# A change to a kernel

A Trainium2 kernel in raw Bass for eight cores. Each change is traced through the code before it is run; then its result is given, and at the end why.

## The inputs

From the reference program:

~~~python
kernel_name = 'mk_hybrid_d1_jaxref_1024_564f90'
~~~

The reference program's inputs, by name, type and shape, before any split over the cores:

~~~text
L0_attn_a_x: float32 [8, 4096, 1024]
L0_attn_a_Wq: float32 [2048, 1024]
L0_attn_a_Wkv_down: float32 [64, 1024]
L0_attn_a_Wk_up: float32 [2048, 64]
L0_attn_a_Wv_up: float32 [2048, 64]
L0_attn_a_Wo: float32 [1024, 2048]
L0_attn_b_q_w: float32 [1024, 1024]
L0_attn_b_q_b: float32 [1024]
L0_attn_b_k_w: float32 [1024, 1024]
L0_attn_b_k_b: float32 [1024]
L0_attn_b_v_w: float32 [1024, 1024]
L0_attn_b_v_b: float32 [1024]
L0_attn_b_out_w: float32 [1024, 1024]
L0_attn_b_out_b: float32 [1024]
L0_attn_b_proj: float32 [256, 64]
L0_attn_b_gamma: float32 [1024]
L0_attn_b_beta: float32 [1024]
L0_ffn_router_indices: int32 [2048, 2]
L0_ffn_routing_weights: float32 [2048, 8]
L0_ffn_gate_up_proj: float32 [8, 1024, 2048]
L0_ffn_gate_up_proj_bias: float32 [8, 2048]
L0_ffn_down_proj: float32 [8, 1024, 1024]
L0_ffn_down_proj_bias: float32 [8, 1024]
~~~

## The kernel

This version passes the check below. Parts that the changes do not touch are left out, as marked.

~~~python
import numpy as np
from contextlib import ExitStack
import concourse.bass as bass
import concourse.mybir as mybir
from concourse.bass_utils import run_bass_kernel_spmd
F32 = mybir.dt.float32
F16 = mybir.dt.float16
I32 = mybir.dt.int32
AX = mybir.AxisListType.X
AF = mybir.ActivationFunctionType
OP = mybir.AluOpType
NCORES = 8
T = 4096
D = 1024
NT = T // 128
A_HEADS = 8
B_HEADS = 16
LN2_EPS = 1e-6
LN_EPS = 1e-5
RSQRT_SEED = 0x5F3759DF
# ... lines 21 to 26 stand in the diff
    ntok, topk = ri.shape
    groups, rows, picks = [], [], []
    for e in range(N_EXP):
        toks = [t for t in range(ntok) if any(int(ri[t, j]) == e for j in range(topk))]
# ... lines 31 to 46 stand in the diff
    GT, groups = rt["GT"], rt["groups"]
    din = lambda n, sh, dt=F32: nc.dram_tensor(n, sh, dt, kind="ExternalInput").ap()
    x_in = din("x", [T, D])
    Wq = din("Wq", [2048, D])
    Wkv = din("Wkv", [64, D])
    Wku = din("Wku", [2048, 64])
    Wvu = din("Wvu", [2048, 64])
    Wo = din("Wo", [D, 2048])
    qw = din("qw", [D, D]); kw = din("kw", [D, D]); vw = din("vw", [D, D]); ow = din("ow", [D, D])
    qbcol = din("qbcol", [128, 8]); kbcol = din("kbcol", [128, 8]); vbcol = din("vbcol", [128, 8])
    ob_rep = din("ob_rep", [128, D])
    gam_rep = din("gam_rep", [128, D]); bet_rep = din("bet_rep", [128, D])
    proj4 = din("proj4", [128, 256])
    W1p = din("W1p", [N_EXP, D, 2048])
    W2 = din("W2", [N_EXP, D, D])
    b1cols = din("b1cols", [128, 16 * N_EXP])
# ... lines 63 to 69 stand in the diff
    xres = dsc("xres", [T, D])
    xnd = dsc("xnd", [2048, D], F16)
    W1c = dsc("W1c", [N_EXP * 1024, 2048], F16)
    W2c = dsc("W2c", [N_EXP * 1024, 1024], F16)
    Bc = dsc("Bc", [4 * 1024, 1024], F16)
    es = ExitStack()
    with es:
        A1 = es.enter_context(nc.sbuf_tensor("A1", [128, 32768], F16))
        A2 = es.enter_context(nc.sbuf_tensor("A2", [128, 24576], F16))
        A3 = es.enter_context(nc.sbuf_tensor("A3", [128, 40960], F16))
        id_sb = es.enter_context(nc.sbuf_tensor("id_sb", [128, 128], F16))
        tri_sb = es.enter_context(nc.sbuf_tensor("tri_sb", [128, 128], F16))
        A4 = es.enter_context(nc.sbuf_tensor("A4", [128, 6656], F16))
        projT2 = es.enter_context(nc.sbuf_tensor("projT2", [128, 256], F16))
        neghalf = es.enter_context(nc.sbuf_tensor("neghalf", [128, 256], F16))
        ones = es.enter_context(nc.sbuf_tensor("ones", [128, 64], F16))
# ... lines 86 to 93 stand in the diff
        rs_a = es.enter_context(nc.sbuf_tensor("rs_a", [128, 2 * 4 * 3], F32))
        scp = [es.enter_context(nc.psum_tensor(f"sc{i}", [128, 1024], F32)) for i in range(2)]
        pv = [es.enter_context(nc.psum_tensor(f"pv{i}", [128, 512], F32)) for i in range(4)]
        pb = [scp[0].ap()[:, 0:512], scp[0].ap()[:, 512:1024], scp[1].ap()[:, 0:512], scp[1].ap()[:, 512:1024],
              pv[0].ap(), pv[1].ap()]
        pt = [pv[2].ap().bitcast(F16), pv[3].ap().bitcast(F16)]
        def v1(ar, c0, cols):
            return ar.ap()[:, c0:c0 + cols]
        def vf(ar, c0, cols_f32):
            return ar.ap().bitcast(F32)[:, c0 // 2:c0 // 2 + cols_f32]
        XT = [[v1(A1, g * 4096 + kc * 512, 512) for kc in range(8)] for g in range(8)]
# ... lines 105 to 129 left out
        aTB = [v1(A1, 16512 + i * 4096, 4096) for i in range(2)]
        stf = [vf(A1, 24704 + j * 520, 260) for j in range(8)]
        st16b = [v1(A1, 28864 + j * 260, 260) for j in range(8)]
        st16r = [v1(A1, 30944 + i * 260, 260) for i in range(2)]
        att = [v1(A1, 31984, 512), v1(A4, 2048, 512)]
        MVB = vf(A1, 32496, 64)
# ... lines 136 to 142 stand in the diff
        vwB = [v1(A2, c * 1024, 1024) for c in range(8)]
        owB = [v1(A2, 8192 + c * 1024, 1024) for c in range(8)]
        gmrf = vf(A2, 16384, 1024)
        btrf = vf(A2, 18432, 1024)
        obrf = vf(A2, 20480, 1024)
        atmB = v1(A2, 22528, 1024)
        atoB = v1(A2, 23552, 512)
        qpT = [v1(A3, i * 2048, 2048) for i in range(2)]
        kpT = [v1(A3, 4096 + i * 2048, 2048) for i in range(2)]
        kpN = [v1(A3, 8192 + i * 2048, 2048) for i in range(2)]
        linB = [[v1(A3, 12288 + (i * 4 + w) * 512, 512) for w in range(2)] for i in range(2)]
        sqB = [[v1(A3, 12288 + (i * 4 + 2 + w) * 512, 512) for w in range(2)] for i in range(2)]
        qwB = [v1(A3, 16384 + c * 1024, 1024) for c in range(8)]
# ... lines 156 to 172 stand in the diff
        sS = [vf(A1, 28800 + i * 1024, 512) for i in range(2)]
        sems = {}
        def S(name):
            if name not in sems:
# ... lines 177 to 187 stand in the diff
        NPAIR = A_HEADS // 2
        NIT = NPAIR * 8
        NPRE = NG + 8 + 2 * NPAIR
        def rows_before(g):
            return 1 + 4 * (g + 1) + max(g - 2, 0)
# ... lines 193 to 223 left out
        NSLOT = 64
        NCH = NSLOT + 8
# ... lines 226 to 233 left out
        for _s in range(NCH):
# ... lines 235 to 249 left out
            if _s + 1 < NSLOT:
                BF += [("f", 6 * (_s + 1) + _i) for _i in range(6)]
        BG_AT = {u: n for n, u in enumerate(BG)}
        BF_AT = {u: n for n, u in enumerate(BF)}
        def norms_of(s):
# ... lines 255 to 261 stand in the diff
            v.tensor_scalar(tt.bitcast(I32), vv.bitcast(I32), 1, None, OP.arith_shift_right).then_inc(S(sem), 1)
            v.wait_ge(S(sem), m + 1)
            v.tensor_scalar(yy.bitcast(I32), tt.bitcast(I32), -1, RSQRT_SEED, OP.mult, OP.add
                            ).then_inc(S(sem), 1)
            v.wait_ge(S(sem), m + 2)
            for r in range(3):
                v.tensor_tensor(tt, yy, yy, OP.mult).then_inc(S(sem), 1)
                v.wait_ge(S(sem), m + 3 * r + 3)
                v.scalar_tensor_tensor(tt, tt, -0.5, vv, OP.mult, OP.mult).then_inc(S(sem), 1)
                v.wait_ge(S(sem), m + 3 * r + 4)
                if r < 2:
                    v.scalar_tensor_tensor(yy, tt, 1.5, yy, OP.add, OP.mult).then_inc(S(sem), 1)
                    v.wait_ge(S(sem), m + 3 * r + 5)
# ... lines 275 to 288 left out
        def gp_rows_ready(g, p):
# ... lines 290 to 293 left out
            if p == 1:
                g.wait_ge(S("b_v"), 2 * NT)
        def gp_rows_in(g, p, u0, u1):
            for u in range(u0, min(u1, GT)):
                if u >= NX:
                    g.wait_ge(S("f_tr"), p * GT + u - NX + 1)
                g.indirect_dma_start(xgS[u % NX], None, xnd, bass.IndirectOffsetOnAxis(idxT.ap()[:, u:u + 1], 0)
                                     ).then_inc(S(f"d_gx{u % NX}"), 16)
        def gp_sums_in(g, p, gi):
            acc = xres if p == 0 else out
# ... lines 304 to 321 stand in the diff
            acc = xres if p == 0 else out
            e, tile0, tiles, n = groups[gi]
# ... lines 324 to 339 stand in the diff
            for dst, w in ((kust, Wku), (vust, Wvu)):
                g.dma_start(out=dst.rearrange("p (c w) -> p c w", c=16),
                            in_=w.rearrange("(c p) w -> c p w", p=128).transpose([1, 0, 2])
                            ).then_inc(S("d_kv"), 16)
            for c in range(16):
                g.dma_start(out=wq_stage[c], in_=Wq[c * 128:(c + 1) * 128, :]).then_inc(S("d_wq"), 16)
            g.wait_ge(S("xb"), NT)
# ... lines 347 to 349 left out
            def root(vv, c0, c1, n):
                yy, tt = yyP[:, c0:c1], ttP[:, c0:c1]
# ... lines 352 to 354 left out
                for r in range(3):
                    g.tensor_tensor(tt, yy, yy, OP.mult).then_inc(S("p_nr"), 1)
                    g.wait_ge(S("p_nr"), 12 * n + 4 * r + 2)
                    g.tensor_tensor(tt, tt, vv, OP.mult).then_inc(S("p_nr"), 1)
                    g.wait_ge(S("p_nr"), 12 * n + 4 * r + 3)
                    g.tensor_scalar(tt, tt, -0.5, 1.5, OP.mult, OP.add).then_inc(S("p_nr"), 1)
                    g.wait_ge(S("p_nr"), 12 * n + 4 * r + 4)
                    if r < 2:
                        g.tensor_tensor(yy, yy, tt, OP.mult).then_inc(S("p_nr"), 1)
                        g.wait_ge(S("p_nr"), 12 * n + 4 * r + 5)
            def rows_root(i):
                g.wait_ge(S("r_ag"), i + 1)
                g.tensor_scalar(vvP[:, 0:1], mvR[:, 1:2], LN_EPS, None, OP.add).then_inc(S("p_vv"), 1)
# ... lines 368 to 373 left out
            for e in range(N_EXP):
                if e >= 2:
                    g.wait_ge(S(f"d_cast{e % 2}"), 96 * (e // 2))
                for dst, src, parts in ((W1c, W1p, 4), (W2c, W2, 2)):
                    rows = D // parts
                    for q in range(parts):
# ... lines 380 to 385 left out
                        g.dma_start(out=dst[e * D + q * rows:e * D + (q + 1) * rows, :],
                                    in_=src[e, q * rows:(q + 1) * rows, :]).then_inc(S(f"d_cast{e % 2}"), 16)
# ... lines 388 to 396 left out
            def prep(i):
                x, r = xoB[i % 3], RB[i % 2]
                g.wait_ge(S(f"d_bo{i % 3}"), 16 * (i // 3 + 1))
                g.wait_ge(S("b_rs"), i + 1)
                if i >= 2:
                    g.wait_ge(S("b_fin"), i - 1)
                g.tensor_scalar(r, x, MVB[:, 2 * i:2 * i + 1], RSB[:, i:i + 1], OP.subtract, OP.mult
                                ).then_inc(S("b_pa"), 1)
                g.wait_ge(S("b_pa"), i + 1)
# ... lines 406 to 416 stand in the diff
                    xin, xout = norms_of(s)
                    lanes = [i for i in range(2) if (xin, xout)[i] is not None]
                    if not lanes:
                        continue
                    c0, c1 = lanes[0], lanes[-1] + 1
                    for i in lanes:
                        if i == 0:
                            g.wait_ge(S("b_agi"), xin + 1)
                            g.tensor_scalar(vvP[:, 0:1], MVB[:, 2 * xin + 1:2 * xin + 2], LN_EPS, None, OP.add
                                            ).then_inc(S("p_vv"), 1)
                        else:
                            g.wait_ge(S("b_ago"), xout + 1)
                            g.tensor_scalar(vvP[:, 1:2], mvO[:, 1:2], LN2_EPS, None, OP.add).then_inc(S("p_vv"), 1)
# ... lines 430 to 433 left out
                    if xin is not None:
                        g.tensor_tensor(RSB[:, xin:xin + 1], yyP[:, 0:1], ttP[:, 0:1], OP.mult).then_inc(S("b_rs"), 1)
                    if xout is not None:
                        if xout > 0:
                            g.wait_ge(S("b_fin"), xout)
                        g.tensor_tensor(rsO, yyP[:, 1:2], ttP[:, 1:2], OP.mult).then_inc(S("b_ro"), 1)
                elif s >= 10 and (s - 10) // 2 < 16:
                    k = (s - 10) // 2
                    g.wait_ge(S("r_ag"), 16 + k + 1)
                    if n > 0 and norms_of(s - 1)[0] is not None:
                        g.wait_ge(S("b_rs"), norms_of(s - 1)[0] + 1)
                    g.tensor_scalar(vvP[:, 0:1], mvR[:, 1:2], LN_EPS, None, OP.add).then_inc(S("p_vv"), 1)
# ... lines 446 to 449 left out
                    g.wait_ge(S("r_xn"), 16 + k)
                    g.tensor_tensor(rsR, yyP[:, 0:1], ttP[:, 0:1], OP.mult).then_inc(S("r_rs"), 1)
            gp_ffn(g, 1)
        def sp_w1(s, p, g, q):
            sl, e = (g + 1) % 2, groups[g][0]
# ... lines 455 to 461 stand in the diff
        def sp_w2(s, p, g):
            e = groups[g][0]
# ... lines 464 to 483 stand in the diff
            s.wait_ge(S("f_tr"), GT)
# ... lines 485 to 499 stand in the diff
                    for q in range(4):
                        sp_w1(s, p, g + 2, q)
                    sp_w2(s, p, g + 2)
# ... lines 503 to 521 stand in the diff
                if i >= 8:
                    s.wait_ge(S("xb"), i - 7)
                s.dma_start(out=xt_n[i % 8], in_=x_in[i * 128:(i + 1) * 128, :]).then_inc(S(f"d_xg{i // 4 % 2}"), 16)
            s.wait_ge(S("pre_pe"), NPRE)
            for i in range(NT + 3):
                if i < NT:
                    if i >= 4:
                        s.wait_ge(S(f"d_st{i % 4}"), 16 * (i // 4))
# ... lines 530 to 540 left out
                if i >= 3:
                    k = i - 3
                    s.wait_ge(S("fil_ev"), FG_AT[("o", k, 1)] + 1)
                    s.dma_start(out=xres[k * 128:(k + 1) * 128, :], in_=xr_n[k % 4]).then_inc(S(f"d_st{k % 4}"), 16)
                    if k < 16:
                        s.wait_ge(S("r_xn"), k + 1)
                        s.dma_start(out=xnd[k * 128:(k + 1) * 128, :], in_=xnB[k % 2]).then_inc(S(f"d_xn{k % 2}"), 16)
            for g in range(min(2, NGRP)):
                sp_b2(s, 0, g)
            for q in range(4):
                s.wait_ge(S(f"d_st{q}"), 16 * 8)
            if NGRP > 1:
                for q in range(2):
                    sp_w1(s, 0, 1, q)
                sp_w2(s, 0, 1)
            sp_ffn(s, 0)
            def xo_in(i):
                if i >= 3:
# ... lines 559 to 571 stand in the diff
                    if i < NT:
                        sp_xi(s, i)
                    if k >= 0:
                        s.wait_ge(S("b_fin"), k + 1)
                        s.dma_start(out=out[k * 128:(k + 1) * 128, :], in_=xoB[k % 3]).then_inc(S(f"d_bst{k % 3}"), 16)
                elif sl >= 11:
                    k = (sl - 11) // 2
                    if k < 16:
                        s.wait_ge(S("r_xn"), 16 + k + 1)
                        s.dma_start(out=xnd[k * 128:(k + 1) * 128, :], in_=xnB[1]).then_inc(S(f"d_xn{k % 2}"), 16)
                    if k + 3 < NT:
                        xo_in(k + 3)
                if sl == NSLOT - 1:
                    s.wait_ge(S("b_qk"), 2 * NSLOT)
                    for q in range(4):
                        sp_w1(s, 1, 0, q)
# ... lines 588 to 604 stand in the diff
                s.wait_ge(S(f"d_bst{q}"), 16 * n_of(q, 3, NT))
            sp_ffn(s, 1)
        def b_bank(t, use):
            n = BG_AT[use]
# ... lines 609 to 642 left out
        def pe_b_v(t, n):
            i, half = n // 2, n % 2
# ... lines 645 to 647 left out
            for kc in range(8):
                mm = t.matmul(bank, xt[:, kc * 512 + (i % 4) * 128:kc * 512 + (i % 4) * 128 + 128],
                              vwB[kc][:, half * 512:(half + 1) * 512], start=(kc == 0), stop=(kc == 7))
            mm.then_inc(S("b_v"), 1)
        def pe_b_qk(t, s, w):
# ... lines 653 to 655 left out
            for kc in range(8):
                mm = t.matmul(bank, (qwB, kwB)[w][kc][:, j * 128:(j + 1) * 128],
                              XTB[b % 2][:, kc * 512:(kc + 1) * 512], start=(kc == 0), stop=(kc == 7))
            mm.then_inc(S("b_qk"), 1)
        def pe_b_feat(t, s, f):
# ... lines 661 to 665 left out
            if f < 4:
# ... lines 667 to 670 left out
                for h in range(2):
                    mm = t.matmul(pair[:, h * 512:(h + 1) * 512], neghalf.ap()[h * 64:(h + 1) * 64, 0:128],
                                  sq[h * 64:(h + 1) * 64, :], start=False, stop=True)
            else:
                for tt in range(2):
                    c0 = ((f - 4) * 2 + tt) * 128
# ... lines 677 to 680 left out
                    for h in range(2):
                        o = h * 512 + tt * 256
                        mm = t.matmul(pair[:, o:o + 256], sq[h * 64:(h + 1) * 64, c0:c0 + 128],
                                      neghalf.ap()[h * 64:(h + 1) * 64, :], start=False, stop=True)
            mm.then_inc(S("b_ft"), 1)
        def pe_b_at(t, s):
            t.wait_ge(S("b_exp"), 6 * s + 4)
            pair = b_pair(t, ("at", s))
            for c in range(4):
                for h in range(2):
                    for mc in range(2):
                        o = mc * 1024 + h * 512 + c * 128
                        mm = t.matmul(pair[:, (c * 2 + h) * 128:(c * 2 + h + 1) * 128], kpT[s % 2][:, o:o + 128],
                                      qpT[s % 2][:, o:o + 128], start=(mc == 0), stop=(mc == 1))
            mm.then_inc(S("b_at"), 1)
        def pe_b_ato(t, s):
            t.wait_ge(S("b_exp"), 6 * s + 4)
            bank = b_bank(t, ("t", s))
            for p in range(2):
                for h in range(2):
                    for mc in range(2):
                        o = mc * 1024 + h * 512 + p * 256
                        mm = t.matmul(bank[:, (p * 2 + h) * 128:(p * 2 + h + 1) * 128], kpT[s % 2][:, o:o + 128],
                                      qpT[s % 2][:, o + 128:o + 256], start=(mc == 0), stop=(mc == 1))
            mm.then_inc(S("b_tt"), 1)
        def pe_b_step(t, s, p):
# ... lines 707 to 709 left out
            if p == 0 or b < 7:
# ... lines 711 to 713 left out
                for h in range(2):
                    for mc in range(2):
                        for c in (2 * p, 2 * p + 1):
                            v0 = c * 1040 + (2 * j + h) * 65
                            o = h * 1024 + c * 256 + mc * 128
                            mm = t.matmul(pv[3].ap()[:, (h * 2 + mc) * 65:(h * 2 + mc + 1) * 65],
# ... lines 720 to 734 left out
            for c in (2 * p, 2 * p + 1):
                for h in range(2):
# ... lines 737 to 745 left out
                    for i, (lhs, rhs) in enumerate(parts):
                        mm = t.matmul(pv[2].ap()[:, o:o + 65], lhs, rhs, start=(i == 0), stop=(i == len(parts) - 1))
# ... lines 748 to 754 left out
        def pe_b_out(t, n):
            i, half = n // 2, n % 2
# ... lines 757 to 759 left out
            for j in range(8):
                o = j * 512 + (i % 4) * 128
                mm = t.matmul(bank, aTB[b % 2][:, o:o + 128], owB[j][:, half * 512:(half + 1) * 512],
                              start=(j == 0), stop=(j == 7))
            mm.then_inc(S("b_o"), 1)
        def pe_ffn_rows_in(t, p, g):
            for u in range(groups[g][1], groups[g][1] + groups[g][2]):
                t.wait_ge(S(f"d_gx{u % NX}"), 16 * (p * n_of(u % NX, NX, GT) + u // NX + 1))
                if p * GT + u >= 2:
                    t.wait_ge(S("f_tev"), p * GT + u - 1)
# ... lines 770 to 774 left out
        def pe_ffn(t, p):
            for g, (e, tile0, tiles, n) in enumerate(groups):
                sl = (g + 1) % 2
                t.wait_ge(S(f"d_w1{sl}"), 64 * (p * n_of((sl + 1) % 2, 2, NGRP) + g // 2 + 1))
                t.wait_ge(S("f_tev"), p * GT + tile0 + tiles)
                for j in range(8):
                    q = p * NJ + 8 * g + j
                    if p == 1 and g == 0 and NSLOT - 7 + j < 2 * NT:
                        pe_b_out(t, NSLOT - 7 + j)
                    for half in range(2):
# ... lines 785 to 792 stand in the diff
                    pe_ffn_rows_in(t, p, g + 1)
                t.wait_ge(S(f"d_w2{g % 2}"), 16 * (p * n_of(g % 2, 2, NGRP) + g // 2 + 1))
                t.wait_ge(S("f_i"), p * NJ + 8 * (g + 1))
                if p == 1 and g == 0:
                    t.wait_ge(S("b_res"), 2 * NT)
                for tt in range(tiles):
                    m = min(128, n - tt * 128)
                    for half in range(2):
                        x = p * ND + 2 * (tile0 + tt) + half
                        if x >= 2:
# ... lines 803 to 809 stand in the diff
            t.wait_ge(S("d_bv"), 32)
            for i in range(4):
                pe_b_x(t, i)
                pe_b_v(t, 2 * i)
# ... lines 814 to 821 left out
            for half in range(2):
                bank = b_bank(t, ("b", half))
                for kc in range(8):
                    mm = t.matmul(bank, vbx[:, kc * 128:(kc + 1) * 128], owB[kc][:, half * 512:(half + 1) * 512],
                                  start=(kc == 0), stop=(kc == 7))
                mm.then_inc(S("b_ob"), 1)
# ... lines 828 to 867 left out
        def pe_program(t):
# ... lines 869 to 887 left out
            def latent(g, n):
                t.wait_ge(S("ptn_ev"), rows_before(g))
                bank = pre_fill(t, n)
                for kc in range(8):
                    mm = t.matmul(bank, wkv2[:, kc * 128:(kc + 1) * 128], XT[g][kc],
# ... lines 893 to 902 left out
            for g in range(NG + 2):
# ... lines 904 to 911 left out
                if g == 4:
                    t.wait_ge(S("d_wq"), 256)
                    for kc in range(8):
                        bank = pre_fill(t, n)
                        for h in range(A_HEADS):
                            for m in range(2):
                                mm = t.matmul(bank[:, h * 64:(h + 1) * 64],
# ... lines 919 to 924 left out
                    for qb in range(2):
                        for j in range(NPAIR):
                            bank = pre_fill(t, n)
                            for kc in range(8):
                                mm = t.matmul(bank, GTh[kc][:, j * 128:(j + 1) * 128], XT[qb][kc],
# ... lines 930 to 935 left out
            def scores(x):
# ... lines 937 to 942 left out
                for hh in range(2):
                    r0 = hh * 64
                    mm = t.matmul(scp[x % 2].ap()[:, hh * 512:(hh + 1) * 512],
# ... lines 946 to 948 left out
            def piece(group, i):
# ... lines 950 to 954 left out
                if kind == "q":
                    mm = t.matmul(bank, GTh[i][:, b * 128:(b + 1) * 128], XT[a][i], start=(i == 0), stop=(i == 7))
                elif kind == "w":
                    t.wait_ge(S("d_wo"), 128)
                    for rr in range(8):
                        mm = t.transpose(bank.bitcast(F16)[:, rr * 128:(rr + 1) * 128],
                                         wo_stage[rr][:, a * 128:(a + 1) * 128], id_sb.ap())
                elif kind == "m":
# ... lines 963 to 966 left out
                    mm = t.matmul(bank[hh * 64:(hh + 1) * 64, :], vust[:, c * 64:(c + 1) * 64],
# ... lines 968 to 1069 left out
        def act_b_exp(a, s, f):
# ... lines 1071 to 1077 left out
            if f < 4:
                dst = (qpT if f < 2 else kpT)[s % 2][:, (f % 2) * 1024:(f % 2 + 1) * 1024]
            else:
                dst = kpN[s % 2].rearrange("p (h x) -> p h x", h=2)[:, :, (f - 4) * 512:(f - 3) * 512]
                src = src.rearrange("p (h x) -> p h x", h=2)
# ... lines 1083 to 1088 left out
        def act_b_state(a, s, p):
# ... lines 1090 to 1093 left out
            if p == 1:
                a.wait_ge(S("b_num"), 2 * s + 1)
                dst = st16b[j]
            else:
                if s >= 2:
                    a.wait_ge(S("b_num"), 2 * s - 2)
                dst = st16r[s % 2]
# ... lines 1101 to 1202 left out
        def dve_ffn(v, p):
            v.wait_ge(S("d_b1"), 16 * (p + 1))
            up = b1c.rearrange("p (e x) -> p e x", e=N_EXP)[:, :, 8:16]
            v.tensor_scalar(up, up, 1.0, None, OP.add).then_inc(S("f_b1"), 1)
            v.wait_ge(S("f_b1"), p + 1)
            for g, (e, tile0, tiles, n) in enumerate(groups):
                if g >= 2:
                    v.wait_ge(S("f_dn"), p * ND + 2 * (groups[g - 2][1] + groups[g - 2][2]))
                for j in range(9):
                    q = p * NJ + 8 * g + j
                    if j < 8:
# ... lines 1214 to 1217 left out
                        v.tensor_scalar(gS[q % 2][:, 0:n], scp[q % 2].ap()[:, 0:n],
                                        b1c[:, bg:bg + 1], 7.0, OP.add, OP.min).then_inc(S("f_g"), 1)
                        v.wait_ge(S("f_up"), q + 1)
                        v.tensor_scalar(uS[q % 2][:, 0:n], scp[q % 2].ap()[:, 512:512 + n],
                                        b1c[:, bu:bu + 1], 8.0, OP.add, OP.min).then_inc(S("f_u"), 1)
                    if j > 0:
                        v.wait_ge(S("f_s"), q)
                        z = sS[(q - 1) % 2][:, 0:n]
                        v.tensor_tensor(z, gS[(q - 1) % 2][:, 0:n], z, OP.mult).then_inc(S("f_t"), 1)
                        v.wait_ge(S("f_t"), q)
                        v.wait_ge(S("f_u"), q)
                        v.scalar_tensor_tensor(ITT[g % 2][:, (j - 1) * 512:(j - 1) * 512 + n],
                                               uS[(q - 1) % 2][:, 0:n], -6.0, z, OP.max, OP.mult
                                               ).then_inc(S("f_i"), 1)
                    if p == 1 and g == 0:
                        dve_b_slot(v, NSLOT + 1 + j)
                v.wait_ge(S(f"d_b2{g % 2}"), 16 * (p * n_of(g % 2, 2, NGRP) + g // 2 + 1))
                for tt in range(tiles):
# ... lines 1236 to 1242 stand in the diff
                        x = xaS[tt][0:m, half * 512:(half + 1) * 512]
                        v.wait_ge(S("f_dn"), p * ND + 2 * u + half + 1)
                        v.scalar_tensor_tensor(x, pv[half].ap()[0:m, :], w, x, OP.mult, OP.add
                                               ).then_inc(S("f_dev"), 1)
        def dve_b_stats(v, src, bn, mv, sem, ag, n):
            for half in range(2):
                op = v.bn_stats(bn[:, half * 6:half * 6 + 6], src[:, half * 512:(half + 1) * 512])
            op.then_inc(S(sem), 1)
            v.wait_ge(S(sem), n)
# ... lines 1252 to 1258 stand in the diff
                v.wait_ge(S("b_ro"), i)
            dve_b_stats(v, RB[i % 2], bnO, mvO, "b_bno", "b_ago", i + 1)
        def dve_b_apply(v, i):
# ... lines 1262 to 1277 stand in the diff
            v.scalar_tensor_tensor(r, r, mvO[:, 0:1], gmrf, OP.subtract, OP.mult).then_inc(S("b_gm"), 1)
        def dve_b_final(v, i):
            r, x = RB[i % 2], xoB[i % 3]
            v.wait_ge(S("b_gm"), i + 1)
            v.wait_ge(S("b_ro"), i + 1)
            v.wait_ge(S("b_pr"), i + 1)
            v.scalar_tensor_tensor(x, r, rsO, x, OP.mult, OP.add).then_inc(S("b_fin"), 1)
# ... lines 1285 to 1287 left out
        def dve_b_rows_out(v, i):
            v.wait_ge(S("r_rs"), 16 + i + 1)
            v.wait_ge(S(f"d_xn{(i + 1) % 2}"), 16 * (8 + (i + 1) // 2))
            v.tensor_scalar(xnB[1], xoB[i % 3], mvR[:, 0:1], rsR, OP.subtract, OP.mult).then_inc(S("r_xn"), 1)
        def dve_b_lin(v, s, w):
            v.wait_ge(S("b_qk"), 2 * s + w + 1)
            if s >= 2:
                v.wait_ge(S("b_ft"), 6 * (s - 2) + (2 if w == 0 else 6))
            v.tensor_scalar(linB[s % 2][w], pv[BG_AT[("qk"[w], s)] % 2].ap(), 0.125,
                            (qb8, kb8)[w].ap()[:, s % 8:s % 8 + 1], OP.mult, OP.add).then_inc(S("b_lin"), 1)
        def dve_b_mask(v, s):
            v.wait_ge(S("b_at"), s + 1)
            if s >= 1:
                v.wait_ge(S("b_num"), 2 * s)
            v.tensor_tensor(atmB.rearrange("p (x w) -> p x w", x=8),
                            scp[BF_AT[("at", s)] % 2].ap().rearrange("p (x w) -> p x w", x=8),
                            tri_sb.ap().unsqueeze(1).to_broadcast([128, 8, 128]), OP.mult).then_inc(S("b_atm"), 1)
# ... lines 1305 to 1325 left out
        def dve_b_res(v, n):
            i, half = n // 2, n % 2
# ... lines 1328 to 1331 left out
        def dve_b_slot(v, s):
            live, proj, odd = s < NSLOT, s + 2 < NSLOT, s % 2 == 1
            tile, rows = norms_of(s - (1 - s % 2))
            done = (s - 10) // 2 if not odd and 10 <= s <= NCH else None
            if s == 0:
                tile, rows = None, None
# ... lines 1338 to 1358 left out
            if odd and rows is not None:
                dve_b_out(v, rows)
            if done is not None and done < 16:
                dve_b_rows(v, done)
            if live:
# ... lines 1364 to 1388 stand in the diff
        def dve_program(v):
            v.wait_ge(S("d_const"), 112)
            v.tensor_copy(projT2.ap()[:, :], pstage).then_inc(S("pre"), 1)
# ... lines 1392 to 1398 stand in the diff
                o = g % 2
                v.wait_ge(S(f"d_xg{o}"), 64 * (g // 2 + 1))
                for q in range(4):
                    for half in range(2):
                        c0 = (o * 4 + q) * 12 + half * 6
                        op = v.bn_stats(st_a.ap()[:, c0:c0 + 6],
# ... lines 1405 to 1407 left out
                for q in range(4):
                    c0 = (o * 4 + q) * 12
# ... lines 1410 to 1412 left out
                var = mv_a.ap()[:, o * 8:o * 8 + 8].rearrange("p (q w) -> p q w", w=2)[:, :, 1]
# ... lines 1414 to 1435 left out
            def add(x):
# ... lines 1437 to 1441 left out
                    v.tensor_tensor(r, expS[(x - 1) % NXP], expS[x % NXP], OP.add).then_inc(S("es"), 1)
                else:
                    v.wait_ge(S("es"), adds_with(x) - 1)
                    v.tensor_tensor(r, r, expS[x % NXP], OP.add).then_inc(S("es"), 1)
# ... lines 1446 to 1480 left out
            for it in range(NIT + 1):
                at, ends, n = fill_at(it) if it < NIT else [], {}, 0
# ... lines 1483 to 1540 left out
        np.concatenate([b1[e].reshape(16, 128).T for e in range(N_EXP)], axis=1))
# ... lines 1542 to 1546 left out
def kernel(**inputs):
    rt, cm = prep_inputs(inputs)
    nc, es = build_program(rt)
# ... lines 1550 to 1558 left out
~~~

## The check

Each version is built for the chip and then run in the instruction-level simulator with its race detector on. The run must end, and the outputs must be finite and agree with the reference within bounds. A version can fail by a data race, a semaphore race, a deadlock, NaN or inf, wrong values, a read of memory that it has not written, or a refusal by the build. The simulator fills memory that was never written with NaN and refuses most reads of bytes that still belong to an earlier tile.

## Change 1, to the kernel above

~~~diff
--- before.py
+++ after.py
@@ -21,6 +21,8 @@
 N_EXP = 8
 EXP_SHIFT = -1.3862943611198906
 MAXG = 512
+def whole_rows(m):
+    return m // 16 * 16 - 16 * (m % 16 == 1)
 def build_routing(router_indices, routing_weights):
     ri = np.asarray(router_indices)
     rw = np.asarray(routing_weights)
@@ -31,16 +33,23 @@
         parts = -(-len(toks) // MAXG)
         for q in range(parts):
             a, b = len(toks) * q // parts, len(toks) * (q + 1) // parts
-            tile0, n = len(rows) // 128, b - a
-            rows += toks[a:b] + [0] * (-n % 128)
-            picks += [[int(ri[t, j]) == e for j in range(topk)] for t in toks[a:b]] + [[False] * topk] * (-n % 128)
+            part = toks[a:b] + toks[b - 1:b] * ((b - a) % 128 == 1)
+            tile0, n = len(rows) // 128, len(part)
+            rows += part + part[-1:] * (-n % 128)
+            picks += [[int(ri[t, j]) == e for j in range(topk)] for t in part] + [[False] * topk] * (-n % 128)
             groups.append((e, tile0, -(-n // 128), n))
     GT = len(rows) // 128
     idx = np.asarray(rows, dtype=np.int32)
+    last = np.zeros((128, GT), dtype=np.int32)
+    for e, tile0, tiles, n in groups:
+        for tt in range(tiles):
+            m = min(128, n - tt * 128)
+            a, at = whole_rows(m), (tile0 + tt) * 128
+            last[0:m - a, tile0 + tt] = idx[at + a:at + m]
     wall = np.take_along_axis(rw, ri, axis=1).astype(np.float32)[idx]
     wtok = np.where(np.asarray(picks, dtype=bool), wall, np.float32(0))
     wtok = wtok.reshape(GT, 128, topk).transpose(1, 2, 0).reshape(128, -1)
-    return dict(GT=GT, groups=groups, idx=np.ascontiguousarray(idx.reshape(GT, 128).T),
+    return dict(GT=GT, groups=groups, idx=np.ascontiguousarray(np.concatenate([idx.reshape(GT, 128).T, last], axis=1)),
                 wtok=np.ascontiguousarray(wtok))
 def build_program(rt):
     nc = bass.Bass("TRN2", target_bir_lowering=False)
@@ -63,7 +72,7 @@
     b2rep = din("b2rep", [N_EXP, 128, D])
     identity = din("identity", [128, 128], F16)
     trimask = din("trimask", [128, 128], F16)
-    idx_in = din("idx", [128, GT], I32)
+    idx_in = din("idx", [128, 2 * GT], I32)
     wtok_in = din("wtok", [128, 2 * GT])
     out = nc.dram_tensor("out", [T, D], F32, kind="ExternalOutput").ap()
     dsc = lambda n, sh, dt=F32: nc.dram_tensor(n, sh, dt, kind="Internal").ap()
@@ -86,8 +95,7 @@
         qb8 = es.enter_context(nc.sbuf_tensor("qb8", [128, 8], F32))
         kb8 = es.enter_context(nc.sbuf_tensor("kb8", [128, 8], F32))
         vbc = es.enter_context(nc.sbuf_tensor("vbc", [128, 8], F32))
-        idxT = es.enter_context(nc.sbuf_tensor("idxT", [128, GT], I32))
-        wtk = es.enter_context(nc.sbuf_tensor("wtk", [128, 2 * GT], F32))
+        idxT = es.enter_context(nc.sbuf_tensor("idxT", [128, 2 * GT], I32))
         wts = es.enter_context(nc.sbuf_tensor("wts", [128, GT], F32))
         st_a = es.enter_context(nc.sbuf_tensor("st_a", [128, 2 * 4 * 12], F32))
         mv_a = es.enter_context(nc.sbuf_tensor("mv_a", [128, 2 * 4 * 2], F32))
@@ -136,7 +144,7 @@
         RSB = vf(A1, 32624, 32)
         bnI, bnO, bnR = [st_a.ap()[:, i:i + 12] for i in (0, 12, 24)]
         mvO, mvR = [st_a.ap()[:, i:i + 2] for i in (36, 38)]
-        vvB, yyB, ttB = [st_a.ap()[:, i:i + 1] for i in (40, 41, 42)]
+        vvB, yyB, ttB = [st_a.ap()[:, i:i + 2] for i in (52, 54, 56)]
         vvP, yyP, ttP = [st_a.ap()[:, i:i + 2] for i in (44, 46, 48)]
         rsO, rsR = [st_a.ap()[:, i:i + 1] for i in (50, 51)]
         rcB = [vf(A1, 32752 + 8 * i, 4) for i in range(2)]
@@ -156,17 +164,19 @@
         kwB = [v1(A3, 24576 + c * 1024, 1024) for c in range(8)]
         xiB = [vf(A3, 32768 + i * 2048, 1024) for i in range(2)]
         xoB = [vf(A3, 36864, 1024), vf(A3, 38912, 1024), xiB[1]]
+        xfB = xiB + xoB[0:2]
         xnB = [v1(A4, i * 1024, 1024) for i in range(2)]
         RB = [vf(A4, 2560 + i * 2048, 1024) for i in range(2)]
         vbx = v1(A4, 4608, 1024)
-        W1S = [v1(A1, 0, 16384), v1(A3, 16384, 16384)]
-        W2S = [v1(A2, 8192 + i * 8192, 8192) for i in range(2)]
-        b2S = [vf(A2, 4096 + i * 2048, 1024) for i in range(2)]
+        W1H = [[[v1(A1, 0, 8192), v1(A1, 8192, 8192)], [v1(A3, 16384, 8192), v1(A3, 24576, 8192)]],
+               [[v1(A1, 0, 8192), v1(A2, 8192, 8192)], [v1(A3, 16384, 8192), v1(A3, 24576, 8192)]]]
+        W2S = [[v1(A2, 8192, 8192), v1(A2, 16384, 8192)], [v1(A1, 8192, 8192), v1(A2, 16384, 8192)]]
+        b2S = [[vf(A4, 2560 + i * 2048, 1024) for i in range(2)], [vf(A2, 4096 + i * 2048, 1024) for i in range(2)]]
         xgS = [v1(A2, i * 1024, 1024) for i in range(4)] + [v1(A4, i * 1024, 1024) for i in range(2)]
         NX = len(xgS)
         XgT = [v1(A3, i * 4096, 4096) for i in range(2)]
         ITT = [v1(A3, 8192, 4096), v1(A3, 32768, 4096)]
-        xaS = [vf(A1, 16384 + i * 2048, 1024) for i in range(4)]
+        xaS = [vf(A1, 16512 + i * 2048, 1024) for i in range(2)] + [vf(A3, 12288 + i * 2048, 1024) for i in range(2)]
         b1c = vf(A4, 2048, 128)
         gS = [vf(A1, 24704 + i * 1024, 512) for i in range(2)]
         uS = [vf(A1, 26752 + i * 1024, 512) for i in range(2)]
@@ -177,11 +187,17 @@
                 sems[name] = es.enter_context(nc.semaphore(name))
             return sems[name]
         pstage = vf(A1, 32256, 256)
+        wtk = vf(A1, 31744, 2 * GT)
         NGRP = len(groups)
         NJ = NGRP * 8
         ND = 2 * GT
         def tiles_before(tt, g):
             return sum(groups[i][2] > tt for i in range(g))
+        def scatter_parts(m):
+            a = whole_rows(m)
+            return [(r0, r1) for r0, r1 in ((0, a), (a, m)) if r1 > r0]
+        def scatters_before(tt, g):
+            return sum(len(scatter_parts(min(128, groups[i][3] - tt * 128))) for i in range(g) if groups[i][2] > tt)
         def n_of(slot, mod, total):
             return len(range(slot, total, mod))
         NG = NT // 4
@@ -255,7 +271,7 @@
             i, k = (s + 11) // 2, (s - 9) // 2
             return (i if i < NT else None, k if 0 <= k < NT else None)
         def xi_at(i):
-            return (i % 2, i // 2 + 1) if i < 6 else (0, i - 2)
+            return (i % 4, i // 4 + 1) if i < 6 else (0, i - 3)
         def kv_before(s):
             return 2 * s if s <= TAIL else 2 * TAIL + (s - TAIL)
         def dve_rsqrt(v, sem, m, vv, yy, tt):
@@ -304,18 +320,18 @@
             e, tile0, tiles, n = groups[gi]
             if gi > 0:
                 for tt in range(groups[gi - 1][2]):
-                    g.wait_ge(S(f"d_sc{tt}"), 16 * (p * tiles_before(tt, NGRP) + tiles_before(tt, gi)))
+                    g.wait_ge(S(f"d_sc{tt}"), 16 * (p * scatters_before(tt, NGRP) + scatters_before(tt, gi)))
             elif p == 0:
                 for q in range(4):
-                    g.wait_ge(S(f"d_st{q}"), 16 * 8)
+                    g.wait_ge(S(f"d_st{q}"), 16 * 4)
             else:
                 for q in range(3):
-                    g.wait_ge(S(f"d_bst{q}"), 16 * n_of(q, 3, NT))
-                g.wait_ge(S("b_num"), 2 * NSLOT)
-                g.wait_ge(S("b_o"), 2 * NT)
+                    g.wait_ge(S(f"d_bst{q}"), 16 * n_of(q, 3, 16))
+                g.wait_ge(S("b_o"), 2 * NT - 8)
+                g.wait_ge(S("b_ft"), 6 * NSLOT)
             for tt in range(tiles):
-                m = min(128, n - tt * 128)
-                g.indirect_dma_start(xaS[tt][0:m, :], None, acc,
+                m = -(-min(128, n - tt * 128) // 16) * 16
+                g.indirect_dma_start(xaS[tt][0:m, :], None, acc[0:2048, :],
                                      bass.IndirectOffsetOnAxis(idxT.ap()[0:m, tile0 + tt:tile0 + tt + 1], 0)
                                      ).then_inc(S(f"d_xa{tt}"), 16)
         def gp_sums_out(g, p, gi):
@@ -324,16 +340,19 @@
             for tt in range(tiles):
                 m = min(128, n - tt * 128)
                 g.wait_ge(S("f_dev"), p * ND + 2 * (tile0 + tt) + 2)
-                g.indirect_dma_start(acc, bass.IndirectOffsetOnAxis(idxT.ap()[0:m, tile0 + tt:tile0 + tt + 1], 0),
-                                     xaS[tt][0:m, :], None).then_inc(S(f"d_sc{tt}"), 16)
+                for r0, r1 in scatter_parts(m):
+                    c = tile0 + tt if r0 == 0 and r1 % 16 == 0 else GT + tile0 + tt
+                    g.indirect_dma_start(acc[0:2048, :],
+                                         bass.IndirectOffsetOnAxis(idxT.ap()[0:r1 - r0, c:c + 1], 0),
+                                         xaS[tt][r0:r1, :], None).then_inc(S(f"d_sc{tt}"), 16)
+        def gp_next_rows(g, p, gi):
+            if gi < NGRP:
+                gp_rows_in(g, p, max(NX, groups[gi][1]), groups[gi][1] + groups[gi][2])
         def gp_ffn(g, p):
-            u = NX
             for gi in range(NGRP):
-                if gi + 1 < NGRP:
-                    end = groups[gi + 1][1] + groups[gi + 1][2]
-                    gp_rows_in(g, p, u, end)
-                    u = max(u, end)
-                gp_sums_in(g, p, gi)
+                if p == 0 or gi > 0:
+                    gp_next_rows(g, p, gi + 1)
+                    gp_sums_in(g, p, gi)
                 gp_sums_out(g, p, gi)
         def gp_program(g):
             g.dma_start(out=kvst[0:64, :], in_=Wkv).then_inc(S("d_kv"), 16)
@@ -406,11 +425,16 @@
                 g.tensor_tensor(r, r, obrf, OP.add).then_inc(S("b_pb"), 1)
                 g.tensor_tensor(x, x, btrf, OP.add).then_inc(S("b_pr"), 1)
             g.wait_ge(S("b_obf"), 2)
+            g.wait_ge(S("d_gb"), 32)
             n, nv = 16, 16
             for s in range(1, NCH + 1):
                 if s == 58:
                     gp_rows_ready(g, 1)
                     gp_rows_in(g, 1, 0, NX)
+                elif s == NSLOT:
+                    gp_sums_in(g, 1, 0)
+                elif s == NSLOT + 4:
+                    gp_next_rows(g, 1, 1)
                 if s % 2 == 1:
                     if s >= 7 and (s - 7) // 2 < NT:
                         prep((s - 7) // 2)
@@ -455,7 +479,7 @@
             s.wait_ge(S(f"d_cast{e % 2}"), 96 * (e // 2 + 1))
             if g >= 2:
                 s.wait_ge(S("f_up"), p * NJ + 8 * (g - 1))
-            s.dma_start(out=W1S[sl].rearrange("p (k w) -> p k w", k=8)[:, 2 * q:2 * q + 2, :],
+            s.dma_start(out=W1H[p][sl][q // 2].rearrange("p (k w) -> p k w", k=4)[:, 2 * (q % 2):2 * (q % 2) + 2, :],
                         in_=W1c.rearrange("(a p) w -> a p w", p=128)[
                             groups[g][0] * 8 + 2 * q:groups[g][0] * 8 + 2 * q + 2, :, :].transpose([1, 0, 2])
                         ).then_inc(S(f"d_w1{sl}"), 16)
@@ -464,20 +488,22 @@
             s.wait_ge(S(f"d_cast{e % 2}"), 96 * (e // 2 + 1))
             if g >= 2:
                 s.wait_ge(S("f_dn"), p * ND + 2 * (groups[g - 2][1] + groups[g - 2][2]))
-            s.dma_start(out=W2S[g % 2].rearrange("p (k w) -> p k w", k=8),
+            s.dma_start(out=W2S[p][g % 2].rearrange("p (k w) -> p k w", k=8),
                         in_=W2c.rearrange("(a p) w -> a p w", p=128)[
                             groups[g][0] * 8:groups[g][0] * 8 + 8, :, :].transpose([1, 0, 2])
                         ).then_inc(S(f"d_w2{g % 2}"), 16)
         def sp_b2(s, p, g):
             if g >= 2:
                 s.wait_ge(S("f_dev"), p * ND + 2 * (groups[g - 2][1] + groups[g - 2][2]))
-            s.dma_start(out=b2S[g % 2], in_=b2rep[groups[g][0], :, :]).then_inc(S(f"d_b2{g % 2}"), 16)
+            s.dma_start(out=b2S[p][g % 2], in_=b2rep[groups[g][0], :, :]).then_inc(S(f"d_b2{g % 2}"), 16)
         def sp_bw(s, i, dst, c0, c1, sem):
             s.dma_start(out=dst.rearrange("p (k w) -> p k w", w=1024),
                         in_=Bc.rearrange("(a p) w -> a p w", p=128)[i * 8 + c0:i * 8 + c1, :, :].transpose([1, 0, 2])
                         ).then_inc(S(sem), 16)
         def sp_bw_in(s):
             s.wait_ge(S("d_castb"), 128)
+            sp_bw(s, 2, v1(A2, 4096, 4096), 4, 8, "d_bv")
+            s.dma_start(out=vbc.ap()[:, :], in_=vbcol).then_inc(S("d_bc"), 16)
             s.wait_ge(S("f_up"), NJ - 8 if NGRP % 2 == 0 else NJ)
             sp_bw(s, 0, v1(A3, 16384, 8192), 0, 8, "d_bqk")
             sp_bw(s, 1, v1(A3, 24576, 8192), 0, 8, "d_bqk")
@@ -485,15 +511,9 @@
             sp_bw(s, 2, v1(A2, 0, 4096), 0, 4, "d_bv")
             s.wait_ge(S("f_dn"), 2 * groups[NGRP - 1][1] if NGRP % 2 == 0 else ND)
             sp_bw(s, 3, v1(A2, 8192, 8192), 0, 8, "d_bow")
-        def sp_b_consts(s):
-            s.dma_start(out=vbc.ap()[:, :], in_=vbcol).then_inc(S("d_bc"), 16)
-            s.wait_ge(S("f_dev"), ND)
-            sp_bw(s, 2, v1(A2, 4096, 4096), 4, 8, "d_bv")
-            for dst, src in ((obrf, ob_rep), (gmrf, gam_rep), (btrf, bet_rep)):
-                s.dma_start(out=dst, in_=src).then_inc(S("d_bc"), 16)
         def sp_sums_done(s, p):
             for tt in range(4):
-                s.wait_ge(S(f"d_sc{tt}"), 16 * (p + 1) * tiles_before(tt, NGRP))
+                s.wait_ge(S(f"d_sc{tt}"), 16 * (p + 1) * scatters_before(tt, NGRP))
         def sp_ffn(s, p):
             for g in range(NGRP):
                 if g + 2 < NGRP:
@@ -503,19 +523,17 @@
                     sp_b2(s, p, g + 2)
                 elif g + 1 == NGRP and p == 0:
                     sp_bw_in(s)
-            if p == 0:
-                sp_b_consts(s)
             sp_sums_done(s, p)
         def sp_xi(s, i):
-            if i >= 6:
+            if i >= 7:
                 s.wait_ge(S("b_xn"), i)
-            elif i >= 2:
-                s.wait_ge(S("b_xn"), i - 1)
-            s.dma_start(out=xiB[xi_at(i)[0]], in_=xres[i * 128:(i + 1) * 128, :]).then_inc(S(f"d_bx{xi_at(i)[0]}"), 16)
+            elif i >= 4:
+                s.wait_ge(S("b_xn"), (1, 2, 5)[i - 4])
+            s.dma_start(out=xfB[xi_at(i)[0]], in_=xres[i * 128:(i + 1) * 128, :]).then_inc(S(f"d_bx{xi_at(i)[0]}"), 16)
         def sp_program(s):
             for dst, src in ((id_sb.ap()[:, :], identity), (tri_sb.ap()[:, :], trimask),
                              (qb8.ap()[:, :], qbcol), (kb8.ap()[:, :], kbcol), (idxT.ap()[:, :], idx_in),
-                             (wtk.ap()[:, :], wtok_in)):
+                             (wtk, wtok_in)):
                 s.dma_start(out=dst, in_=src).then_inc(S("d_const"), 16)
             s.dma_start(out=pstage, in_=proj4).then_inc(S("d_const"), 16)
             for i in range(NT):
@@ -559,13 +577,18 @@
                     s.wait_ge(S(f"d_bst{i % 3}"), 16 * (i // 3))
                     if i - 3 < 16:
                         s.wait_ge(S("r_xn"), 16 + i - 2)
-                elif i == 2:
-                    s.wait_ge(S("b_xn"), 6)
+                else:
+                    s.wait_ge(S("b_xn"), (3, 4, 6)[i])
                 s.dma_start(out=xoB[i % 3], in_=xres[i * 128:(i + 1) * 128, :]).then_inc(S(f"d_bo{i % 3}"), 16)
-            for i in range(7):
+            for i in range(4):
+                sp_xi(s, i)
+            s.dma_start(out=obrf, in_=ob_rep).then_inc(S("d_bc"), 16)
+            for i in range(4, 7):
                 sp_xi(s, i)
             for i in range(3):
                 xo_in(i)
+            for dst, src in ((gmrf, gam_rep), (btrf, bet_rep)):
+                s.dma_start(out=dst, in_=src).then_inc(S("d_gb"), 16)
             for sl in range(2, NCH + 1):
                 if sl % 2 == 0:
                     i, k = (sl + 12) // 2, (sl - 10) // 2
@@ -588,17 +611,19 @@
                 if sl == NSLOT + 1:
                     s.wait_ge(S("b_tr"), NSLOT)
                     s.dma_start(out=b1c, in_=b1cols).then_inc(S("d_b1"), 16)
+                    s.wait_ge(S("b_num"), 2 * NSLOT)
+                    sp_w2(s, 1, 0)
                     if NGRP > 1:
-                        s.wait_ge(S("b_num"), 2 * NSLOT)
-                        for q in range(4):
+                        for q in range(2):
                             sp_w1(s, 1, 1, q)
                 if sl == NSLOT + 3:
                     s.wait_ge(S("b_v"), 2 * NT)
                     for g in range(min(2, NGRP)):
                         sp_b2(s, 1, g)
-                if sl == NCH - 1:
+                if sl == NCH - 1 and NGRP > 1:
                     s.wait_ge(S("b_o"), 2 * NT)
-                    sp_w2(s, 1, 0)
+                    for q in range(2, 4):
+                        sp_w1(s, 1, 1, q)
             if NGRP > 1:
                 sp_w2(s, 1, 1)
             for q in range(3):
@@ -785,8 +810,9 @@
                         if q >= 2:
                             t.wait_ge(S(("f_g", "f_u")[half]), q - 1)
                         for k in range(8):
-                            c0 = k * 2048 + j * 256 + half * 128
-                            mm = t.matmul(scp[q % 2].ap()[:, half * 512:half * 512 + n], W1S[sl][:, c0:c0 + 128],
+                            c0 = (k % 4) * 2048 + j * 256 + half * 128
+                            mm = t.matmul(scp[q % 2].ap()[:, half * 512:half * 512 + n],
+                                          W1H[p][sl][k // 4][:, c0:c0 + 128],
                                           XgT[g % 2][:, k * 512:k * 512 + n], start=(k == 0), stop=(k == 7))
                         mm.then_inc(S(("f_gt", "f_up")[half]), 1)
                 if g + 1 < NGRP:
@@ -803,7 +829,7 @@
                             t.wait_ge(S("f_dev"), x - 1)
                         for k in range(8):
                             mm = t.matmul(pv[half].ap()[0:m, :], ITT[g % 2][:, k * 512 + tt * 128:k * 512 + tt * 128 + m],
-                                          W2S[g % 2][:, k * 1024 + half * 512:k * 1024 + (half + 1) * 512],
+                                          W2S[p][g % 2][:, k * 1024 + half * 512:k * 1024 + (half + 1) * 512],
                                           start=(k == 0), stop=(k == 7))
                         mm.then_inc(S("f_dn"), 1)
         def pe_b(t):
@@ -1236,7 +1262,7 @@
                     u, m = tile0 + tt, min(128, n - tt * 128)
                     w = wts.ap()[0:m, u:u + 1]
                     v.wait_ge(S(f"d_xa{tt}"), 16 * (p * tiles_before(tt, NGRP) + tiles_before(tt, g + 1)))
-                    v.scalar_tensor_tensor(xaS[tt][0:m, :], b2S[g % 2][0:m, :], w, xaS[tt][0:m, :], OP.mult, OP.add
+                    v.scalar_tensor_tensor(xaS[tt][0:m, :], b2S[p][g % 2][0:m, :], w, xaS[tt][0:m, :], OP.mult, OP.add
                                            ).then_inc(S("f_b2"), 1)
                     v.wait_ge(S("f_b2"), p * GT + u + 1)
                     for half in range(2):
@@ -1252,7 +1278,7 @@
             v.bn_aggr(mv, bn).then_inc(S(ag), 1)
         def dve_b_in(v, i):
             v.wait_ge(S(f"d_bx{xi_at(i)[0]}"), 16 * xi_at(i)[1])
-            dve_b_stats(v, xiB[xi_at(i)[0]], bnI, MVB[:, 2 * i:2 * i + 2], "b_bni", "b_agi", i + 1)
+            dve_b_stats(v, xfB[xi_at(i)[0]], bnI, MVB[:, 2 * i:2 * i + 2], "b_bni", "b_agi", i + 1)
         def dve_b_out(v, i):
             v.wait_ge(S("b_res"), 2 * i + 2)
             if i > 0:
@@ -1262,16 +1288,20 @@
             v.wait_ge(S("b_rs"), i + 1)
             if i >= 1:
                 v.wait_ge(S("b_xt"), i)
-            v.tensor_scalar(xnB[0], xiB[xi_at(i)[0]], MVB[:, 2 * i:2 * i + 1], RSB[:, i:i + 1],
+            v.tensor_scalar(xnB[0], xfB[xi_at(i)[0]], MVB[:, 2 * i:2 * i + 1], RSB[:, i:i + 1],
                             OP.subtract, OP.mult).then_inc(S("b_xn"), 1)
-        def dve_b_first(v, i):
-            dve_b_in(v, i)
-            v.wait_ge(S("b_agi"), i + 1)
-            v.tensor_scalar(vvB, MVB[:, 2 * i + 1:2 * i + 2], LN_EPS, None, OP.add).then_inc(S("b_vv"), 1)
-            v.wait_ge(S("b_vv"), i + 1)
-            dve_rsqrt(v, "b_nr", 10 * i, vvB, yyB, ttB)
-            v.scalar_tensor_tensor(RSB[:, i:i + 1], ttB, 1.5, yyB, OP.add, OP.mult).then_inc(S("b_rs"), 1)
-            dve_b_apply(v, i)
+        def dve_b_first(v, i, n, k):
+            for q in range(i, i + n):
+                dve_b_in(v, q)
+            v.wait_ge(S("b_agi"), i + n)
+            var = MVB.rearrange("p (t w) -> p t w", w=2)[:, i:i + n, 1]
+            vv, yy, tt = vvB[:, 0:n], yyB[:, 0:n], ttB[:, 0:n]
+            v.tensor_scalar(vv, var, LN_EPS, None, OP.add).then_inc(S("b_vv"), 1)
+            v.wait_ge(S("b_vv"), k + 1)
+            dve_rsqrt(v, "b_nr", 10 * k, vv, yy, tt)
+            v.scalar_tensor_tensor(RSB[:, i:i + n], tt, 1.5, yy, OP.add, OP.mult).then_inc(S("b_rs"), n)
+            for q in range(i, i + n):
+                dve_b_apply(v, q)
         def dve_b_gamma(v, i):
             r = RB[i % 2]
             v.wait_ge(S("b_ago"), i + 1)
@@ -1364,25 +1394,26 @@
                 dve_b_sum(v, s, 1)
                 dve_b_attn(v, s, 1)
         def dve_b(v):
-            dve_b_first(v, 0)
-            v.wait_ge(S("d_bc"), 64)
             for j in range(8):
                 op = v.memset(stf[j], 0.0)
             op.then_inc(S("b_z"), 1)
             for i in range(2):
                 v.memset(vB[i].rearrange("p (x w) -> p x w", w=65)[:, :, 64:65], 1.0).then_inc(S("b_one"), 1)
+            v.wait_ge(S("d_bc"), 16)
             v.tensor_copy(vbx.rearrange("p (k w) -> p k w", k=8),
                           vbc.ap().unsqueeze(2).to_broadcast([128, 8, 128])).then_inc(S("b_vbx"), 1)
-            for i in range(1, 5):
-                dve_b_first(v, i)
+            dve_b_first(v, 0, 2, 0)
+            dve_b_first(v, 2, 2, 1)
+            dve_b_first(v, 4, 1, 2)
             for s in range(2):
                 for w in range(2):
                     dve_b_lin(v, s, w)
+            v.wait_ge(S("d_bc"), 32)
             for half in range(2):
                 v.wait_ge(S("b_ob"), half + 1)
                 o = obrf[:, half * 512:(half + 1) * 512]
                 v.tensor_tensor(o, pv[BG_AT[("b", half)] % 2].ap(), o, OP.add).then_inc(S("b_obf"), 1)
-            dve_b_first(v, 5)
+            dve_b_first(v, 5, 1, 3)
             v.wait_ge(S("b_z"), 1)
             for s in range(NSLOT + 1):
                 dve_b_slot(v, s)
@@ -1392,7 +1423,7 @@
             v.memset(neghalf.ap()[:, :], -0.5).then_inc(S("pre"), 1)
             v.tensor_scalar_mul(qb8.ap()[:, :], qb8.ap()[:, :], 0.125).then_inc(S("pre"), 1)
             v.tensor_scalar_mul(kb8.ap()[:, :], kb8.ap()[:, :], 0.125).then_inc(S("pre"), 1)
-            v.tensor_tensor(wts.ap()[:, :], wtk.ap()[:, 0:GT], wtk.ap()[:, GT:2 * GT], OP.add).then_inc(S("pre"), 1)
+            v.tensor_tensor(wts.ap()[:, :], wtk[:, 0:GT], wtk[:, GT:2 * GT], OP.add).then_inc(S("pre"), 1)
             v.wait_ge(S("pre"), 5)
             v.memset(ones.ap()[:, :], 1.0).then_inc(S("ones_a"), 1)
             def stats(g):
~~~

### Trace

1. The hunks in order.
 - Routing: `whole_rows`; a duplicated last token when `(b - a) % 128 == 1`; padding with the last token; a second index block `last`, so idx becomes [128, 2*GT].
 - SBUF: `wtk` moves to A1 31744; `vvB/yyB/ttB` become two columns at st_a 52/54/56.
 - Views: `xfB` has four slots; `W1H`, `W2S`, `b2S` are indexed by pass; `xaS` moves to A1 16512 and A3 12288.
 - Pool: `scatter_parts`, `scatters_before`; lower `d_st`, `d_bst`, `b_o` thresholds; acc cut to rows 0:2048; gathers rounded to 16 rows; pass-1 sums at s=64 and rows at s=68; a `d_gb` wait.
 - SP: the upper half of vwB and vbc load early; `sp_b_consts` is gone; obrf is on `d_bc`, gmrf/btrf on `d_gb`; pass-1 W1/W2 loads are reordered.
 - PE: the split W1 and the new W2 views.
 - DVE: `dve_b_first` in pairs, `b_rs` raised by n, `d_bc` waits of 16 and 32.

2. Routing. For m=128, `whole_rows` gives 128: one part, main column. m=33 gives 32-16=16: parts (0,16) and (16,33), the second using `last[0:17]`. m=17 gives 0: one part (0,17), column GT, and `last` starts at a=0. m=2 gives (0,2). m=1 would give -16, but a remainder of 1 is turned into 2 by the duplicate. The duplicate has the same picks, so both rows hold the same value and either write is right. `d_sc` is counted with the same function that issues the scatters, so those totals agree.

3. Small moves. `wtk` has 512 half-columns before pstage at 32256, enough for GT up to 128. Both lie in XT[7]; DVE's `v.wait_ge(S("pre"), 5)` comes after the sum that reads wtk and before the stats that feed later tiles. st_a has 96 columns, and 52 to 57 are clear of vvP at 44 to 49 and rsO/rsR at 50/51.

4. Pass-1 weights. g=0 uses W1H[1][1] in A3 and W2S[1][0] = A1 8192..16384. The W2 load follows `s.wait_ge(S("b_tr"), NSLOT)` and `s.wait_ge(S("b_num"), 2 * NSLOT)`, the guards under which that range was loaded before. g=1 puts W1 quarters 2 and 3 over owB at A2 8192, after `b_o` >= 64. PE's slice `(k % 4) * 2048` in half `k // 4` matches SP's `q // 2`, `2 * (q % 2)`. Four loads still make 64 on `d_w10`. This part closes.

5. Can Pool at s=64 deadlock? `gp_sums_in(g, 1, 0)` waits for `b_o` >= 56, `b_ft` >= 384 and the first sixteen stores. Output 55 belongs to tile 27, whose prep ran at Pool s=61. Features are interleaved a slot ahead. The wait for 56 also frees aTB[0]: outputs 56 to 63 are block 7, in aTB[1]. `b_ft` at its last value ends the linB/sqB reads under A3 12288. At s=68 `gp_next_rows` needs `f_tr` for group 0, which PE must finish before `pe_ffn(1)`. No cycle shows.

6. Does the lower `d_st` threshold open a hole in pass 0? The rows are within 2048, held by stores k<16: four per semaphore, so 64. The store of tile k+4 follows a wait for that of tile k, so the counts do not mix. The new xaS addresses overlap XT[4], the start of XT[5] and A3 12288, whose phase-A users are partly left out, as are the waits in `gp_rows_ready`. The printed lines neither prove nor refute an overlap there.

7. The xi ring. Loads 0 to 3 take slots 0 to 3; load 4 waits `b_xn` 1, load 5 waits 2, load 6 waits 5 with slot 0 count 3, load 7 waits 7 with count 4. xo 0, 1 and 2 wait 3, 4 and 6, matching xoB[0], xoB[1] and xiB[1]. Each `d_bx` reuse is gated by a consumer that passed the earlier wait. Closed.

8. Paired `dve_b_first`. The second `bn_stats` overwrites bnI without a wait on the first `bn_aggr`. This is a write after a read on one in-order engine, and the Trainium skill's page on VectorE says the next op does not start until the pipe is empty; its warning concerns reads after writes. Those are waited: `b_agi` >= i+n before var, `b_rs` before apply. The calls raise `b_rs` by 2+2+1+1 = 6, as Pool's xin=6 expects. `b_nr` uses 10 per call with k = 0..3.

9. b2S[0] now lies over RB and vbx in A4. vbx is written by DVE after its last b2S read, which was waited through `f_b2`; RB is written by Pool only after `b_obf`. vwB's upper half at A2 4096 no longer lies under b2S in pass 0, and PE waits for the full `d_bv` 32.

10. The `d_bc` counts. SP issues in `sp_bw_in` `s.dma_start(out=vbc.ap()[:, :], in_=vbcol).then_inc(S("d_bc"), 16)`. Later, after `sp_sums_done` and four unguarded `sp_xi`, it issues `s.dma_start(out=obrf, in_=ob_rep).then_inc(S("d_bc"), 16)`. DVE does `v.wait_ge(S("d_bc"), 16)` and copies vbc to vbx; later it waits 32 before using obrf. The old code waited once for 64, the total.

11. Is obrf's issue ordered after vbc's arrival, or after DVE's wait? Between the two DMAs SP waits on `f_up`, `f_dn` and `d_sc`. These come from PE, and from Pool scatters that follow `f_dev`. All DVE increments behind them precede `dve_b`, where the `d_bc` wait stands. None waits on `d_bc`. The first wait that depends on DVE having passed 16 is `sp_xi(4)` on `b_xn` >= 1, issued after obrf.

12. Does the shared queue save it? The Trainium skill's DMA page says completion is not FIFO per issuing engine, and that two DMAs in flight on one semaphore let a wait be met by a mixture of their increments. For example, vbc at 10 and obrf at 6 make 16 while part of vbc is missing. The earlier issue makes that unlikely in time, but nothing orders it. `d_gb` has no such partial wait: Pool waits for the full 32.

13. Weighing. The `d_bc` wait of 16 can be met by increments of either DMA on every schedule in the ordering sense, and a race detector judges ordering. The early pass-0 gather into xaS is only possible trouble behind unseen lines. The forecast is a semaphore race on `d_bc`. If the detector treats SP's DMAs as ordered, the riskiest new access is that early gather.

Verdict before the run: it fails with a semaphore race (chance of passing: 30 in 100).

### Result

The version failed with a semaphore race.

~~~text
SemaphoreRace: SP (I-3433) increments semaphore 175:d_bc from 16 to 32 and is not ordered after DVE (I-39691)'s wait for it >= 16, which can be met by SP (I-3417) (incremented it to 16) and also by this update: on hardware the wait may pass after either.
~~~

## Trying a fix

Steps 10 to 12 of the trace found this fault. SP (I-3417) is the `vbc` load that takes 175:d_bc to 16, SP (I-3433) the `obrf` load that takes it to 32, and DVE (I-39691) the new wait for 16. The repair tried here orders the second load after the first one's completion.

~~~diff
--- before.py
+++ after.py
@@ -583,4 +583,5 @@
             for i in range(4):
                 sp_xi(s, i)
+            s.wait_ge(S("d_bc"), 16)
             s.dma_start(out=obrf, in_=ob_rep).then_inc(S("d_bc"), 16)
             for i in range(4, 7):
~~~

With SP's wait, `obrf` is issued only after all 16 increments of `vbc`, which are the ones that DVE's wait counts, so its increments can no longer meet that wait. SP issued `vbc` earlier and nothing behind that load depends on `obrf`, so no cycle arises, and the total stays 32. The partial waits on `d_bst` and `d_bx` are ordered in the same way. What remains is a hidden race on the early `xaS` gathers or moved buffers, behind left-out lines. Chance of passing: 77 in 100.

The patched version failed with a data race.

~~~text
RaceCondition: Single-core race (core 0)
WRITE(st_a) without proper synchronization with prior op READ(st_a) which is DVE instruction #1557, but this WRITE is only synchronized with DVE instructions through #1556.
Prior Instruction I-39698 : DVE BNStatsAggregate out=[dt.float32@A1_set+16248:[[16384, 128], [1, 2]]] in=[dt.float32@st_a_set:[[96, 128], [1, 12]]]  update:S[b_agi]++1
Current Instruction I-39700 : DVE BNStats out=[dt.float32@st_a_set:[[96, 128], [1, 6]]] in=[dt.float32@A3_set+17408:[[20480, 128], [1, 512]]] 
~~~

### A second try, on top of the first

The semaphore race on `d_bc` is gone; a second fault that it hid now shows. `dve_b_first(v, 0, 2, 0)` runs `dve_b_in` for tiles 0 and 1 back to back over one scratch, `bnI` in `st_a`. I-39698 is tile 0's `bn_aggr`, DVE #1557, reading its 12 columns. I-39700 is tile 1's first `bn_stats`, writing the first 6. Between them DVE has waited only `b_bni` >= 1, which covers #1556; `b_agi` >= i + n comes after both tiles. Queue order is no completion, so step 8 of the trace was wrong to accept it. The old one-tile call waited `b_agi` >= i + 1 before the next tile. The repair needs that wait inside the loop. `dve_b_first(v, 2, 2, 1)` has the same slip and is mended with it, while the paired root stays.

~~~diff
--- before.py
+++ after.py
@@ -1295,5 +1295,5 @@
             for q in range(i, i + n):
                 dve_b_in(v, q)
-            v.wait_ge(S("b_agi"), i + n)
+                v.wait_ge(S("b_agi"), q + 1)
             var = MVB.rearrange("p (t w) -> p t w", w=2)[:, i:i + n, 1]
             vv, yy, tt = vvB[:, 0:n], yyB[:, 0:n], ttB[:, 0:n]
~~~

Each `bn_aggr` now completes before the next tile's `bn_stats` rewrites `bnI`, and the last pass of the loop waits for i + n, so the variance read stays covered. Only DVE raises `b_agi`, once per tile, so no count changes and no cycle arises. The reuse of `vvB`, `yyB` and `ttB` is covered by the `b_nr` and `b_rs` waits. Still open are later races, above all the pass-1 gathers into `xaS` at slot 64 and the moved W2 views. Chance of passing: 77 in 100.

The patched version passed the check.

The passing run confirms both waits together and bears out no later race; no run had the second wait alone, and the patched version was not run on a chip. The patch cures both faults. It gives up issuing `obrf` while `vbc` is in flight and overlapping the paired statistics. The second cause's "has waited only `b_bni` >= 1" between the two operations is false: that wait precedes the `bn_aggr`, and tile 1's `d_bx1` wait stands between them.

## Why change 1 failed

The rule for `d_bc` is in the first message, and the Trainium skill's DMA page agrees: increments of two DMAs in flight on one semaphore can mix, and a wait can pass with part of the first load missing. The starting kernel was protected because DVE waited once for 64, the total of `vbc` and three more loads.

The rule for `bnI` is that DVE's own queue order does not count as completion: scratch that a DVE instruction reads may be rewritten by a later one only after a wait that covers that read or an explicit drain. The starting kernel had it, since `dve_b_first` waited for `b_agi` before it went on to the next tile. The change moved that wait behind both tiles.

A chip could read a stale `vbc`. That needs `vbc` still in flight when `obrf` is issued, which the long FFN between them makes unlikely; not run.

The trace in hindsight. The forecast was right, and by the real cause. Steps 10 to 12 decided it. Step 11's list of SP's waits leaves out `s.wait_ge(S("f_tr"), GT)` in `sp_bw_in`; its conclusion holds, since that wait too is for pass-0 FFN work that comes before `dve_b`.

Step 8 is false where it accepts the second `bn_stats` without a wait on the first `bn_aggr`. It leans on "the next op does not start until the pipe is empty", but the same VectorE page adds that a next op that is not held starts earlier. The first try's run reported exactly that pair, so the change held a second fault, which the forecast missed.

Step 6 rested on left-out lines about the early pass-0 gather. The patched version keeps that gather and passed, so in the simulator the doubt did not turn into a failure.

To carry over. When one wait for a semaphore's total is split into waits for partial counts, check that each later DMA on that semaphore is issued only after the partial count is known reached or the waiter has passed. Otherwise the loads need separate semaphores. When a wait is moved out of a per-tile step to serve several tiles, check that it did not also guard the reuse of that step's scratch.
